# Fetching the residual rows one mix step at a time, and moving the final layernorm and residual add one step later in the mixed tail

A Trainium2 kernel in raw Bass, reviewed for correctness before it was run.

## The reference

~~~python
import numpy as np
import jax
import jax.numpy as jnp
def _softmax(x, axis=-1):
    return jax.nn.softmax(x, axis=axis)
def _gelu(x):
    return jax.nn.gelu(x, approximate=True)
def _silu(x):
    return jax.nn.silu(x)
def _sigmoid(x):
    return jax.nn.sigmoid(x)
def _layernorm(x, axis=-1, eps=1e-05):
    m = jnp.mean(x, axis=axis, keepdims=True)
    v = jnp.var(x, axis=axis, keepdims=True)
    return (x - m) / jnp.sqrt(v + eps)
def _scatter_add(tgt, idx, src, axis=0):
    return tgt.at[idx].add(src)
def _segment_sum(src, seg, n):
    return jax.ops.segment_sum(src, seg, n)
kernel_name = 'mk_sandwich_d1_jaxref_r4_3f0395'
def setup_inputs(seed: int=0):
    np.random.seed(seed)
    _w = jnp.asarray
    def _L0_attn_setup():
        import jax, jax.numpy as jnp
        import numpy as np
        D_MODEL = 256
        N_HEADS = 16
        D_HEAD = D_MODEL // N_HEADS
        SCALE = 1.0 / np.sqrt(D_HEAD).astype(np.float32)
        def _feature_map(x):
            return jax.nn.elu(x) + 1.0
        key = jax.random.key(seed)
        ks = jax.random.split(key, 7)
        b, s = (4, 512)
        w = 1.0 / np.sqrt(D_MODEL).astype(np.float32)
        return {'x': jax.random.normal(ks[0], (b, s, D_MODEL), dtype=jnp.float32), 'Wq': jax.random.normal(ks[1], (D_MODEL, D_MODEL), dtype=jnp.float32) * w, 'Wk': jax.random.normal(ks[2], (D_MODEL, D_MODEL), dtype=jnp.float32) * w, 'Wv': jax.random.normal(ks[3], (D_MODEL, D_MODEL), dtype=jnp.float32) * w, 'Wo': jax.random.normal(ks[4], (D_MODEL, D_MODEL), dtype=jnp.float32) * w, 'Wg': jax.random.normal(ks[5], (N_HEADS, D_MODEL), dtype=jnp.float32) * w, 'bg': jax.random.normal(ks[6], (N_HEADS,), dtype=jnp.float32) * 0.02}
    _L0_attn_in = _L0_attn_setup()
    def _L0_ffn_setup():
        import jax, jax.numpy as jnp
        import numpy as np
        EXPERTS = 8
        TOP_K = 2
        def swiglu(x, w1, w2, w3):
            h = x @ w1
            return h * jax.nn.sigmoid(h) * (x @ w2) @ w3
        key = jax.random.key(seed)
        ks = jax.random.split(key, 9)
        B, S, D = (4, 512, 256)
        H = 2 * D
        s = 0.02
        x = jax.random.normal(ks[0], (B, S, D), dtype=jnp.float32)
        gate_w = jax.random.normal(ks[1], (D, EXPERTS), dtype=jnp.float32) * s
        ew1 = jax.random.normal(ks[2], (EXPERTS, D, H), dtype=jnp.float32) * s
        ew2 = jax.random.normal(ks[3], (EXPERTS, D, H), dtype=jnp.float32) * s
        ew3 = jax.random.normal(ks[4], (EXPERTS, H, D), dtype=jnp.float32) * s
        sw1 = jax.random.normal(ks[5], (D, H), dtype=jnp.float32) * s
        sw2 = jax.random.normal(ks[6], (D, H), dtype=jnp.float32) * s
        sw3 = jax.random.normal(ks[7], (H, D), dtype=jnp.float32) * s
        return {'x': x, 'gate_w': gate_w, 'ew1': ew1, 'ew2': ew2, 'ew3': ew3, 'sw1': sw1, 'sw2': sw2, 'sw3': sw3}
    _L0_ffn_in = _L0_ffn_setup()
    _d = {'L0_attn_x': _L0_attn_in['x'], 'L0_attn_Wq': _L0_attn_in['Wq'], 'L0_attn_Wk': _L0_attn_in['Wk'], 'L0_attn_Wv': _L0_attn_in['Wv'], 'L0_attn_Wo': _L0_attn_in['Wo'], 'L0_attn_Wg': _L0_attn_in['Wg'], 'L0_attn_bg': _L0_attn_in['bg'], 'L0_ffn_gate_w': _L0_ffn_in['gate_w'], 'L0_ffn_ew1': _L0_ffn_in['ew1'], 'L0_ffn_ew2': _L0_ffn_in['ew2'], 'L0_ffn_ew3': _L0_ffn_in['ew3'], 'L0_ffn_sw1': _L0_ffn_in['sw1'], 'L0_ffn_sw2': _L0_ffn_in['sw2'], 'L0_ffn_sw3': _L0_ffn_in['sw3']}
    _x0 = _d['L0_attn_x']
    _d['L0_attn_x'] = jax.random.normal(jax.random.fold_in(jax.random.key(seed), 1), (2, 2048, 256), dtype=_x0.dtype)
    del _x0
    return _d
def reference(L0_attn_x, L0_attn_Wq, L0_attn_Wk, L0_attn_Wv, L0_attn_Wo, L0_attn_Wg, L0_attn_bg, L0_ffn_gate_w, L0_ffn_ew1, L0_ffn_ew2, L0_ffn_ew3, L0_ffn_sw1, L0_ffn_sw2, L0_ffn_sw3):
    def _L0_attn_ref(x, Wq, Wk, Wv, Wo, Wg, bg):
        import jax, jax.numpy as jnp
        import numpy as np
        D_MODEL = 256
        N_HEADS = 16
        D_HEAD = D_MODEL // N_HEADS
        SCALE = 1.0 / np.sqrt(D_HEAD).astype(np.float32)
        def _feature_map(x):
            return jax.nn.elu(x) + 1.0
        b, s, _ = x.shape
        q = (x @ Wq.T).reshape(b, s, N_HEADS, D_HEAD)
        k = (x @ Wk.T).reshape(b, s, N_HEADS, D_HEAD)
        v = (x @ Wv.T).reshape(b, s, N_HEADS, D_HEAD)
        q = _feature_map(q * SCALE)
        k = _feature_map(k)
        gate = jax.nn.sigmoid(x @ Wg.T + bg)
        qt = jnp.moveaxis(q, 1, 0)
        kt = jnp.moveaxis(k, 1, 0)
        vt = jnp.moveaxis(v, 1, 0)
        gt = jnp.moveaxis(gate, 1, 0)
        S0 = jnp.zeros((b, N_HEADS, D_HEAD, D_HEAD), dtype=x.dtype)
        def step(S, inp):
            q_t, k_t, v_t, g_t = inp
            S = g_t[:, :, None, None] * S + k_t[..., :, None] * v_t[..., None, :]
            y_t = jnp.einsum('bhi,bhij->bhj', q_t, S)
            return (S, y_t)
        _, ys = jax.lax.scan(step, S0, (qt, kt, vt, gt))
        y = jnp.moveaxis(ys, 0, 1).reshape(b, s, D_MODEL)
        return y @ Wo.T
    def _L0_ffn_ref(x, gate_w, ew1, ew2, ew3, sw1, sw2, sw3):
        import jax, jax.numpy as jnp
        import numpy as np
        EXPERTS = 8
        TOP_K = 2
        def swiglu(x, w1, w2, w3):
            h = x @ w1
            return h * jax.nn.sigmoid(h) * (x @ w2) @ w3
        B, S, D = x.shape
        gate_out = x @ gate_w
        top_v, top_i = jax.lax.top_k(gate_out, TOP_K)
        masked = jnp.full_like(gate_out, -1e+20)
        bi = jnp.arange(B)[:, None, None]
        si = jnp.arange(S)[None, :, None]
        masked = masked.at[bi, si, top_i].set(top_v)
        probs = jax.nn.softmax(masked, axis=-1)
        chosen = jnp.zeros_like(gate_out, dtype=bool).at[bi, si, top_i].set(True)
        w = jnp.where(chosen, probs, 0.0)
        def one_expert(w1, w2, w3, we):
            return swiglu(x, w1, w2, w3) * we[..., None]
        out = jax.vmap(one_expert, in_axes=(0, 0, 0, 2))(ew1, ew2, ew3, w).sum(0)
        out = out + swiglu(x, sw1, sw2, sw3)
        return out
    x = L0_attn_x
    x = x + _layernorm(_L0_attn_ref(_layernorm(x, axis=-1), L0_attn_Wq, L0_attn_Wk, L0_attn_Wv, L0_attn_Wo, L0_attn_Wg, L0_attn_bg), axis=-1)
    x = x + _layernorm(_L0_ffn_ref(_layernorm(x, axis=-1), L0_ffn_gate_w, L0_ffn_ew1, L0_ffn_ew2, L0_ffn_ew3, L0_ffn_sw1, L0_ffn_sw2, L0_ffn_sw3), axis=-1)
    return x
_drawn_inputs = setup_inputs
def setup_inputs(seed=0):
    import zlib
    import numpy as np
    out = dict(_drawn_inputs(seed))
    spreads = {}
    factors = {'L0_attn_bg': 2.829}
    for name, (base, spread) in spreads.items():
        noise = np.random.default_rng([zlib.crc32(name.encode()), seed]).standard_normal(out[name].shape)
        drawn = base * np.exp(spread * noise) if base else spread * noise
        out[name] = jnp.asarray(drawn.astype(out[name].dtype))
    for name, factor in factors.items():
        out[name] = (out[name] * factor).astype(out[name].dtype)
    return out
~~~

## The kernel before

This version passed the check below.

Parts that the change does not touch are left out, as marked.

~~~python
from contextlib import ExitStack
import concourse.bass as bass
from concourse import mybir
ALU = mybir.AluOpType
ACT = mybir.ActivationFunctionType
F32 = mybir.dt.float32
F16 = mybir.dt.float16
BF16 = mybir.dt.bfloat16
U32 = mybir.dt.uint32
I32 = mybir.dt.int32
AX_X = mybir.AxisListType.X
RMAX = bass.bass_isa.ReduceOp.max
EPS = 1e-5
class Step:
    def __init__(self, half, side, kind=None):
        self.half, self.side, self.kind = half, side, kind
    @staticmethod
    def of(i):
        return Step(i // 2, i % 2)
    def __add__(self, d):
        q = self.side + d
        return Step(self.half + q // 2, q % 2, self.kind)
# ... lines 23 to 25 left out
    @property
    def fixed(self):
        return isinstance(self.half, int)
def due(eng, sem, per, step, k):
    n = step.index * per + k
    if step.fixed and n <= 0:
        return
    eng.wait_ge(sem, n)
def due_dma(eng, sems, step, n=1):
    if step.fixed and step.half < 0:
        return
    eng.wait_ge(sems[step.side], (step.half + 1) * (16 * n))
def sandwich_kernel(nc, x, Wq, Wk, Wv, Wo, Wg, bg, gate_w, ew1, ew2, ew3, sw1, sw2, sw3, out):
    P = 128
    B, SEQ, D = x.shape
    HEADS = Wg.shape[0]
    DH = D // HEADS
    SCALE = float(DH) ** -0.5
    KC = D // P
    GH = P // DH
    GR = HEADS // GH
    SETH = 4
    NS = B * HEADS // SETH
    C = SEQ // P
    TOK = B * SEQ
    E = gate_w.shape[1]
    TOPK = 2
    H = ew1.shape[2]
    HC = H // P
    NE = E + 1
    HEAD = 6
    MW = KC * H
    CAP = TOK + P
    SHARED = E * CAP
    ROWS = SHARED + TOK
    ST = TOK // P
    RT = TOPK * TOK // P + E
    VW = 3 * DH
    NT = ST + RT
    EARLY = 12
    T0 = EARLY + RT
    assert (B, GR, KC, TOPK) == (2, 2, 2, 2) and C % 2 == 0 and HC * D == MW and RT % 2 == 0
    assert EARLY % 4 == 0 and 8 < EARLY < C
    ctx = ExitStack()
    with ctx:
        def sem(name):
            return ctx.enter_context(nc.semaphore(name))
        def sb(name, shape, dt=F32):
            return ctx.enter_context(nc.sbuf_tensor(name, shape, dt))
        xs_d = nc.dram_tensor("xs_scratch", [ROWS, D], F32).ap()
        ys_d = nc.dram_tensor("ys_scratch", [RT * P, D], F32).ap()
        x1_d = nc.dram_tensor("x1_scratch", [TOK, D], F32).ap()
        bank = [ctx.enter_context(nc.psum_tensor(f"bank{n}", [P, 512], F32)) for n in range(8)]
        W = sb("W", [P, NE, 3, MW])
# ... lines 80 to 98 left out
        te_i = sb("te_i", [P, E], I32)
        s_w = [sem(f"s_w_loaded{n}") for n in range(2)]
        s_init = sem("s_init")
        s_vinit = sem("s_vinit")
        dve_chain = sem("dve_chain")
        phase_a = ExitStack()
        def sa(name, shape, dt=F32):
            return phase_a.enter_context(nc.sbuf_tensor(name, shape, dt))
# ... lines 107 to 192 left out
        S = {n: sem(n) for n in names}
        CONSTANTS = 24
        x_loaded = [sem(f"x_loaded{n}") for n in range(2)]
        xr_loaded = [sem(f"xr_loaded{n}") for n in range(2)]
        x1_stored = [sem(f"x1_stored{n}") for n in range(2)]
        xs_stored = [sem(f"xs_stored{n}") for n in range(2)]
        scattered = [sem(f"scattered{n}") for n in range(2)]
        s_total = sem("s_total")
        s_totals = sem("s_totals")
        s_pad = sem("s_pad_rows")
        s_padded = sem("s_padded")
        s_wmax = sem("s_wmax")
        s_wall = sem("s_wmax_all")
        s_scale = sem("s_scale")
        s_tab = sem("s_table")
        x_by_step = x.rearrange("b (c p) d -> c p b d", p=P)
        x1_by_step = x1_d.rearrange("(b c p) d -> c p b d", b=B, p=P)
        xs_by_step = xs_d[SHARED:SHARED + TOK, :].rearrange("(b c p) d -> c p b d", b=B, p=P)
        def settle(eng):
# ... lines 212 to 216 left out
        FIRST, LAST = -1, C
        LOOP = (3, C - 1)
# ... lines 219 to 226 left out
        def has(step):
            return not step.fixed or 0 <= step.index < C
        def sync_a(sp):
            for n, w in enumerate((Wq, Wk, Wv, Wo)):
# ... lines 231 to 239 left out
            def body(i):
# ... lines 241 to 244 left out
                if has(a3):
                    due(sp, S["x1_ready"], 1, a3 + -2, 1)
                    sp.dma_start(x_res[a3.side][:, :, :], x_by_step[a3.index]).then_inc(xr_loaded[a3.side], 16)
                    due(sp, S["x1_ready"], 1, a3, 1)
                    sp.dma_start(x1_by_step[a3.index], x1[a3.side][:, :, :]).then_inc(x1_stored[a3.side], 16)
                    due(sp, S["xn2_ready"], B, a3, B)
                    sp.dma_start(xs_by_step[a3.index], xn2[a3.side][:, :, :]).then_inc(xs_stored[a3.side], 16)
# ... lines 252 to 258 left out
        def scalar_a(act):
            load_experts(act, 0, HEAD)
            act.wait_ge(S["wT_done"], 5)
            for n in range(5):
                act.activation(free2(wT[:, n]), bank[n][:, :], ACT.Copy, scale=SCALE if n == 0 else 1.0)\
                   .then_inc(S["wT_ready"], 1)
            def feature(i, src, done, r_ready, e_ready, used, dst):
                due(act, S[done], 1, i, 1)
                due(act, S["ek_ready" if done == "q_done" else "eq_ready"], 1,
                    i + -1 if done == "q_done" else i, 1)
                act.activation(rneg[:, :], src[:, :], ACT.Relu, scale=-1.0).then_inc(S[r_ready], 1)
                due(act, S[r_ready], 1, i, 1)
                due(act, S[used], 1, i + -1, 1)
                act.activation(dst[:, :], rneg[:, :], ACT.Exp, scale=-1.0).then_inc(S[e_ready], 1)
            def body(i):
                a1, a2, a3 = i + 1, i, i + -1
                if has(a1):
# ... lines 276 to 282 left out
                    for g in range(GR):
                        act.activation(eg[:, g].rearrange("p b t -> p (b t)"), X0[:, g * B * P:(g + 1) * B * P],
                                       ACT.Exp, bias=nbg[:, g:g + 1], scale=-1.0).then_inc(S["eg_ready"], 1)
                if has(a3):
                    due(act, S["xn2T_done"], 1, a3, 1)
# ... lines 288 to 312 left out
        def pool_a(pool):
# ... lines 314 to 364 left out
            def body(i):
# ... lines 366 to 375 left out
                if has(a3):
# ... lines 377 to 383 left out
                    due(pool, S["ln_ready"], B, a3, B)
                    due_dma(pool, xr_loaded, a3)
                    due_dma(pool, x1_stored, a3 + -2)
                    due(pool, S["xn2_ready"], B, a3 + -2, B)
                    pool.tensor_tensor(free2(x1[a3.side][:, :, :]), free2(ln_o[:, :, :]),
# ... lines 389 to 426 left out
                if has(a3):
                    due(pool, S["pos_ready"], 1, a3, 1)
                    due(pool, S["xn2_ready"], B, a3, B)
                    for b in range(B):
                        for k in range(TOPK):
                            settle(pool)
                            pool.indirect_dma_start(
                                xs_d[:, :], bass.IndirectOffsetOnAxis(
                                    ap=posi[a3.side][:, b * TOPK + k:b * TOPK + k + 1], axis=0),
                                xn2[a3.side][:, b, :], None).then_inc(scattered[a3.side], 16)
                if a3.fixed and a3.index == 1:
                    pool.wait_ge(s_wmax, 1)
                    pool.partition_all_reduce(wmax[:, 1, 0:HEAD], wmax[:, 0, 0:HEAD], P, RMAX).then_inc(s_wall, 1)
            run_bodies(pool, body)
            pool.wait_ge(s_pad, 1)
            for e in range(E):
                settle(pool)
                pool.indirect_dma_start(xs_d[:, :], bass.IndirectOffsetOnAxis(ap=pad_row[:, e:e + 1], axis=0),
                                        zrow[:, :], None).then_inc(s_padded, 16)
        def tensor_a(pe):
# ... lines 447 to 499 left out
            def body(i):
# ... lines 501 to 533 left out
                if A1:
                    due(pe, S["xnT_ready"], 1, a1, 1)
                    due(pe, S["ln_ready"], B, a1 + -2, B)
                    if not A3 and a1.index > 0:
                        due(pe, S["v_ready"], B, a1 + -1, B)
                    project(a1, 0, X0, "q_done")
# ... lines 540 to 613 left out
        def scales(link, dve, first, end):
            V = nc.vector
# ... lines 616 to 624 left out
        def vector_a(dve):
            V = nc.vector
# ... lines 627 to 637 left out
            def where(s):
                return s * B // NS, (s % (NS // B)) // (NS // B // GR), s % (GH // SETH)
            chains = {n: sem(f"dve_{n}_chain") for n in ("s1", "so", "s2", "S", "top", "wt", "pos")}
            def stat(i, key, src, st, mv, ready):
                for b in range(B):
# ... lines 643 to 675 left out
            def body(i):
# ... lines 677 to 683 left out
                if A1:
                    due_dma(dve, x_loaded, a1)
                    due(dve, S["rstd1_ready"], 2, a1 + -2, 1)
                    due(dve, S["xn_ready"], B, a1 + -1, B)
# ... lines 688 to 718 left out
                if A3:
                    due(dve, S["rstd2_ready"], 2, a3, 2)
                    due(dve, S["x1_stats"], B, a3, B)
                    due_dma(dve, xs_stored, a3 + -2)
                    due_dma(dve, scattered, a3 + -2, B * TOPK)
                    due(dve, S["xn2T_done"], 1, a3 + -2, 1)
                    normalise(xn2[a3.side], [x1[a3.side][:, b, :] for b in range(B)], mv2, rs2, "xn2_ready")
# ... lines 726 to 784 left out
                if A3:
# ... lines 786 to 790 left out
                    due(dve, c, 3, a3, 2)
                    V.tensor_copy(wts_all[:, bass.ds(a3.index, 1), :, 0], wtmp[:, 1, :].unsqueeze(1)).then_inc(c, 1)
                    V.tensor_tensor(wts_all[:, bass.ds(a3.index, 1), :, 1], wtmp[:, 1, :].unsqueeze(1),
                                    ew[:, :].unsqueeze(1), ALU.mult).then_inc(S["wts_ready"], 1)
                if A2:
                    weigh(a2, 7)
                if A3:
# ... lines 798 to 800 left out
                    N = 3 + B * TOPK
# ... lines 802 to 807 left out
                    for b in range(B):
                        for k in range(TOPK):
                            V.tensor_tensor_reduce(out=oh[:, b, k, :], in0=oh[:, b, k, :], in1=slot[:, b, :],
                                                   scale=1.0, scalar=0.0, op0=ALU.mult, op1=ALU.add,
                                                   accum_out=posf[:, b * TOPK + k:b * TOPK + k + 1]).then_inc(c, 1)
                    due(dve, c, N, a3, 1 + B * TOPK)
                    due_dma(dve, scattered, a3 + -2, B * TOPK)
                    V.tensor_copy(place_all[:, bass.ds(a3.index, 1), :], posf[:, :].unsqueeze(1)).then_inc(c, 1)
                    V.tensor_copy(choice_all[:, bass.ds(a3.index, 1), :].rearrange("p c (b k) -> p (c b) k", b=B),
                                  mif[:, :, 0:TOPK]).then_inc(c, 1)
                    V.tensor_copy(posi[a3.side][:, :], posf[:, :]).then_inc(S["pos_ready"], 1)
                if A2:
# ... lines 820 to 828 left out
                    for b in range(B):
                        for g in range(GR):
                            V.scalar_tensor_tensor(state[:, b, g, :], state[:, b, g, :],
                                                   gam[a2.side][:, g, b, P - 1:P], um[:, b, g, :],
                                                   ALU.mult, ALU.add).then_inc(S["state_ready"], 1)
                if a3.fixed and a3.index == 1:
                    largest(0, HEAD)
            run_bodies(dve, body)
# ... lines 837 to 864 left out
            link(V.tensor_tensor(tg[:, 0], tile_f[:, :].unsqueeze(2).broadcast_to([1, RT, E]),
                                 end.unsqueeze(1).broadcast_to([1, RT, E]), ALU.is_ge))
            link(V.tensor_reduce(tb[:, 0, :], tg[:, 0], AX_X, ALU.add))
            link(V.tensor_tensor(tg[:, 1], tg[:, 0], tiles.unsqueeze(1).broadcast_to([1, RT, E]), ALU.mult))
            link(V.tensor_reduce(tb[:, 1, :], tg[:, 1], AX_X, ALU.add))
            link(V.tensor_tensor(tb[:, 2, :], tile_f[:, :], tb[:, 1, :], ALU.subtract))
            link(V.tensor_scalar(tb[:, 3, :], tb[:, 0, :], float(CAP), None, ALU.mult))
            link(V.scalar_tensor_tensor(tb[:, 4, :], tb[:, 2, :], float(P), tb[:, 3, :], ALU.mult, ALU.add))
            link(V.tensor_scalar(tb[:, 5, :], tb[:, 0, :], float(E), None, ALU.is_lt))
            link(V.tensor_tensor(tb[:, 6, :], tb[:, 4, :], tb[:, 5, :], ALU.mult))
            link(V.tensor_scalar(tb[:, 0, :], tb[:, 0, :], float(E - 1), 1.0, ALU.min, ALU.add))
            link(V.tensor_copy(tab[:, 0, :], tb[:, 0, :]))
            V.tensor_copy(tab[:, 1, :], tb[:, 6, :]).then_inc(s_tab, 1)
        phase_a.close()
        phase_b = ExitStack()
        def sc(name, shape, dt=F32):
            return phase_b.enter_context(nc.sbuf_tensor(name, shape, dt))
        wtmp_b = [sc(f"wtmp_b{n}", [P, MW]) for n in range(2)]
        wtmp_p = sc("wtmp_p", [P, 3, MW])
        xt = [sc(f"xt{n}", [P, D]) for n in range(2)]
        xh = [sc(f"xh{n}", [P, KC, P], F16) for n in range(2)]
        xl = [sc(f"xl{n}", [P, KC, P], F16) for n in range(2)]
        sl = [sc(f"sl{n}", [P, H]) for n in range(2)]
        gg = [sc(f"gg{n}", [P, H]) for n in range(2)]
        gh = [sc(f"gh{n}", [P, HC, P], F16) for n in range(2)]
        gl = [sc(f"gl{n}", [P, HC, P], F16) for n in range(2)]
        yo = [sc(f"yo{n}", [P, D]) for n in range(2)]
        ysh = sc("ysh", [P, ST, D])
        gi = [sc(f"gi{n}", [P, B * TOPK], U32) for n in range(2)]
        ya = [[[sc(f"ya{n}_{b}{k}", [P, D]) for k in range(TOPK)] for b in range(B)] for n in range(2)]
        cmb = [sc(f"cmb{n}", [P, B, D]) for n in range(2)]
        lnc = [sc(f"lnc{n}", [P, B, D]) for n in range(2)]
        x1c = W[:, 1:NE].rearrange("p e m n -> p (e m n)")[:, 0:B * C * D].rearrange(
            "p (b c d) -> p b c d", b=B, c=C)
        stc = [sc(f"stc{n}", [P, B, 6]) for n in range(2)]
        mvc = [sc(f"mvc{n}", [P, B, 2]) for n in range(2)]
        vec = [sc(f"vec{n}", [P, B]) for n in range(2)]
        rsc = [sc(f"rsc{n}", [P, B]) for n in range(2)]
        shiftc = [sc(f"shiftc{n}", [P, B]) for n in range(2)]
        pT, pH1, pH2, pGT, pYB = bank[0], bank[1:3], bank[3:5], bank[5], bank[6:8]
        namesB = ("late_chain pool_split experts_split w_scaled w_high w_low xtT_done xh_ready xl_ready h1_done h2_done"
                  " silu_ready gg_ready ggT_done gh_ready gl_ready y_done yo_ready").split()
        T = {n: sem("b_" + n) for n in namesB}
        xt_loaded = [sem(f"xt_loaded{n}") for n in range(2)]
        yo_stored = [sem(f"yo_stored{n}") for n in range(2)]
        namesC = "gi_ready mix1 mix2 stat1 stats_ready vare vare2 rstd_ready shift_ready lnc_ready oc_ready".split()
        U = {n: sem("c_" + n) for n in namesC}
        x1_loaded = sem("x1_loaded")
        ya_loaded = [sem(f"ya_loaded{n}") for n in range(2)]
        out_stored = sem("out_stored")
        HOOK = (EARLY // 4, EARLY // 2 - 1)
        MIX0 = RT + C + 3
        ENDS = MIX0 + C + 4
        def run_tiles(eng, body, largest_late=None, scale_late=None):
            def turns(first, end, kind):
                with eng.Fori(first, end) as j:
                    body(Step(j, 0, kind))
                    body(Step(j, 1, kind))
            def peeled(first, end):
                for t in range(first, end):
                    body(Step.of(t))
            peeled(-2, 4)
            turns(2, HOOK[0], "early")
            if largest_late:
                largest_late()
            turns(HOOK[0], HOOK[1], "early")
            if scale_late:
                scale_late()
            peeled(EARLY - 2, EARLY + 4)
            turns(EARLY // 2 + 2, T0 // 2 - 1, "routed")
            peeled(T0 - 2, T0 + 2)
            turns(T0 // 2 + 1, MIX0 // 2, "late")
            peeled(MIX0 // 2 * 2, MIX0 // 2 * 2 + 6)
            turns(MIX0 // 2 + 3, NT // 2 - 1, "mixed")
            peeled(NT - 2, ENDS)
        def is_tile(t):
            return not t.fixed or 0 <= t.index < NT
        def is_routed(t):
            return EARLY <= t.index < T0 if t.fixed else t.kind == "routed"
        def chunk(t):
            early = t.index < EARLY if t.fixed else t.kind == "early"
            return t.index if early else t.index - RT
        def is_step(c):
            return 0 <= c.index < C if c.fixed else c.kind == "mixed"
        def entry(eng, row, t, most):
            return eng.value_load(tab[0:1, row, bass.ds(t.index - EARLY, 1)], min_val=0, max_val=most)
        def expert_of(eng, t):
            if not is_routed(t):
                return bass.ds(0, 1)
            if t.fixed and t.index == EARLY:
                eng.wait_ge(s_tab, 1)
            return bass.ds(entry(eng, 0, t, E), 1)
        def sync_b(sp):
            for n in range(2):
                sp.wait_ge(xs_stored[n], 16 * C // 2)
            def body(t):
                if is_tile(t + 2):
                    u = t + 2
                    if is_routed(u):
                        if u.fixed and u.index == EARLY:
                            for n in range(2):
                                sp.wait_ge(scattered[n], 16 * B * TOPK * C // 2)
                            sp.wait_ge(s_padded, 16 * E)
                            sp.wait_ge(s_tab, 1)
                        e, row = entry(sp, 0, u, E), entry(sp, 1, u, SHARED - P)
                        sp.wait_ge(T["experts_split"], e)
                        settle(sp)
                    else:
                        row = chunk(u) * P + SHARED
                    due(sp, T["xtT_done"], 1, t, 1)
                    sp.dma_start(xt[t.side][:, :], xs_d[bass.ds(row, P), :]).then_inc(xt_loaded[t.side], 16)
                u = t + -2
                if is_tile(u) and is_routed(u):
                    due(sp, T["yo_ready"], 1, u, 1)
                    sp.dma_start(ys_d[bass.ds((u.index - EARLY) * P, P), :], yo[u.side][:, :])\
                      .then_inc(yo_stored[u.side], 16)
                if u.fixed and u.index == T0 - 1:
                    for n in range(2):
                        sp.wait_ge(x1_stored[n], 16 * C // 2)
                    for b in range(B):
                        sp.dma_start(x1c[:, b], x1_d[b * SEQ:(b + 1) * SEQ, :].rearrange("(c p) d -> p c d", p=P))\
                          .then_inc(x1_loaded, 16)
                c = t + -(MIX0 + 3)
                if is_step(c):
                    due(sp, U["oc_ready"], 1, c, 1)
                    sp.dma_start(out.rearrange("b (c p) d -> c p b d", p=P)[c.index],
                                 x1c[:, :, bass.ds(c.index, 1), :].rearrange("p b c d -> p (b c) d"))\
                      .then_inc(out_stored, 16)
            run_tiles(sp, body)
            sp.wait_ge(out_stored, 16 * C)
        def tensor_b(pe):
            mm = nc.tensor.matmul
            pe.wait_ge(T["w_low"], 3)
            def turn_x(t):
                due_dma(pe, xt_loaded, t)
                for k in range(KC):
                    last = nc.tensor.transpose(pT[:, k * P:(k + 1) * P], xt[t.side][:, k * P:(k + 1) * P], ident[:, :])
                last.then_inc(T["xtT_done"], 1)
            def turn_g(t):
                due(pe, T["gg_ready"], 1, t, 1)
                for c in range(HC):
                    last = nc.tensor.transpose(pGT[:, c * P:(c + 1) * P], gg[t.side][:, c * P:(c + 1) * P], ident[:, :])
                last.then_inc(T["ggT_done"], 1)
            def hidden(t, e, m, dst, done, between=None):
                n = 0
                for k in range(KC):
                    if k == 1 and between is not None:
                        between()
                    for a, s in ((xh, 0), (xh, 1), (xl, 0)):
                        last = mm(dst[t.side][:, :], a[t.side][:, k, :],
                                  W16[:, e, m, s, k * H:(k + 1) * H], start=(n == 0), stop=(n == 3 * KC - 1))
                        n += 1
                last.then_inc(T[done], 1)
            def project(t, e):
                due(pe, T["gl_ready"], 1, t, 1)
                n = 0
                for c in range(HC):
                    for a, s in ((gh, 0), (gh, 1), (gl, 0)):
                        last = mm(pYB[t.side][:, 0:D], a[t.side][:, c, :],
                                  W16[:, e, 2, s, c * D:(c + 1) * D], start=(n == 0), stop=(n == 3 * HC - 1))
                        n += 1
                last.then_inc(T["y_done"], 1)
            def transposes(t):
                due(pe, T["yo_ready"], 1, t + -4, 1)
                if is_tile(t + -1):
                    turn_g(t + -1)
                if is_tile(t + 1):
                    turn_x(t + 1)
            def body(t):
                if t.fixed and t.index > NT + 1:
                    return
                if is_tile(t):
                    e = expert_of(pe, t)
                if is_tile(t + -2):
                    e_before = expert_of(pe, t + -2)
                if is_tile(t):
                    due(pe, T["xl_ready"], 1, t, 1)
                    hidden(t, e, 0, pH1, "h1_done", between=lambda: transposes(t))
                else:
                    transposes(t)
                if is_tile(t):
                    hidden(t, e, 1, pH2, "h2_done")
                if is_tile(t + -2):
                    project(t + -2, e_before)
            run_tiles(pe, body)
        def scalar_b(act):
            for m in range(3):
                act.wait_ge(T["w_scaled"], m + 1)
                act.activation(W16[:, 0, m, 0, :], wtmp_b[m % 2][:, :], ACT.Copy).then_inc(T["w_high"], 1)
            def body(t):
                if is_tile(t + -1):
                    u = t + -1
                    due(act, T["ggT_done"], 1, u, 1)
                    due(act, T["y_done"], 1, u + -2, 1)
                    act.activation(gh[u.side][:, :, :].rearrange("p c t -> p (c t)"), pGT[:, :], ACT.Copy)\
                       .then_inc(T["gh_ready"], 1)
                if is_tile(t + 1):
                    u = t + 1
                    due(act, T["xtT_done"], 1, u, 1)
                    due(act, T["h2_done"], 1, u + -2, 1)
                    act.activation(xh[u.side][:, :, :].rearrange("p k t -> p (k t)"), pT[:, 0:D], ACT.Copy)\
                       .then_inc(T["xh_ready"], 1)
                if is_tile(t):
                    e = expert_of(act, t)
                    due(act, T["h1_done"], 1, t, 1)
                    due(act, T["gg_ready"], 1, t + -2, 1)
                    act.activation(sl[t.side][:, :], pH1[t.side][:, :], ACT.Silu, scale=w_scale[:, 0, e])\
                       .then_inc(T["silu_ready"], 1)
                if is_tile(t + -2):
                    u = t + -2
                    e = expert_of(act, u)
                    due(act, T["y_done"], 1, u, 1)
                    if is_routed(u):
                        due_dma(act, yo_stored, u + -(EARLY + 2))
                        dst = yo[u.side][:, :]
                    else:
                        dst = ysh[:, bass.ds(chunk(u), 1), :].rearrange("p a d -> p (a d)")
                    act.activation(dst, pYB[u.side][:, 0:D], ACT.Copy, scale=w_scale[:, 2, e])\
                       .then_inc(T["yo_ready"], 1)
                c = t + -MIX0
                if is_step(c):
                    due(act, U["shift_ready"], 1, c, 1)
                    due(act, U["oc_ready"], 1, c + -2, 1)
                    for b in range(B):
                        act.activation(lnc[c.side][:, b, :], cmb[c.side][:, b, :], ACT.Identity,
                                       bias=shiftc[c.side][:, b:b + 1], scale=rsc[c.side][:, b:b + 1])\
                           .then_inc(U["lnc_ready"], 1)
            act.wait_ge(s_scale, 1)
            run_tiles(act, body)
        def vector_b(dve):
            V = nc.vector
            dve.wait_ge(s_scale, 1)
            for m in range(3):
                V.tensor_scalar(wtmp_b[m % 2][:, :], W[:, 0, m, :], w_scale[:, 1, 0:1], None, ALU.mult)\
                 .then_inc(T["w_scaled"], 1)
                dve.wait_ge(T["w_high"], m + 1)
                dve.wait_ge(T["w_scaled"], m + 1)
                V.tensor_tensor(W16[:, 0, m, 1, :], wtmp_b[m % 2][:, :], W16[:, 0, m, 0, :], ALU.subtract)\
                 .then_inc(T["w_low"], 1)
            n = [0]
            def link(ins):
                n[0] += 1
                ins.then_inc(T["late_chain"], 1)
                dve.wait_ge(T["late_chain"], n[0])
            def mix(c):
                due_dma(dve, ya_loaded, c, B * TOPK)
                due(dve, T["yo_ready"], 1, c + (RT + C), 1)
                due(dve, U["lnc_ready"], B, c + -2, B)
                for b in range(B):
                    V.scalar_tensor_tensor(cmb[c.side][:, b, :], ya[c.side][b][0][:, :],
                                           wts_all[:, bass.ds(c.index, 1), b, 0],
                                           ysh[:, bass.ds(c.index + b * C, 1), :].rearrange("p c d -> p (c d)"),
                                           ALU.mult, ALU.add).then_inc(U["mix1"], 1)
                for b in range(B):
                    due(dve, U["mix1"], B, c, b + 1)
                    V.scalar_tensor_tensor(cmb[c.side][:, b, :], ya[c.side][b][1][:, :],
                                           wts_all[:, bass.ds(c.index, 1), b, 1],
                                           cmb[c.side][:, b, :], ALU.mult, ALU.add).then_inc(U["mix2"], 1)
                for b in range(B):
                    due(dve, U["mix2"], B, c, b + 1)
                    V.bn_stats(stc[c.side][:, b, :], cmb[c.side][:, b, :]).then_inc(U["stat1"], 1)
                for b in range(B):
                    due(dve, U["stat1"], B, c, b + 1)
                    if b == 0:
                        due(dve, U["shift_ready"], 1, c + -2, 1)
                    settle(dve)
                    V.bn_aggr(mvc[c.side][:, b, :], stc[c.side][:, b, :]).then_inc(U["stats_ready"], 1)
            def residual(c):
                due(dve, U["lnc_ready"], B, c, B)
                if c.fixed and c.index == 0:
                    dve.wait_ge(x1_loaded, 16 * B)
                x_ = x1c[:, :, bass.ds(c.index, 1), :].rearrange("p b c d -> p (b c) d")
                V.tensor_tensor(x_, lnc[c.side][:, :, :], x_, ALU.add).then_inc(U["oc_ready"], 1)
            def body(t):
                if is_tile(t + -1):
                    u = t + -1
                    due(dve, T["gh_ready"], 1, u, 1)
                    due(dve, T["y_done"], 1, u + -2, 1)
                    V.tensor_tensor(gl[u.side][:, :, :].rearrange("p c t -> p (c t)"), pGT[:, :],
                                    gh[u.side][:, :, :].rearrange("p c t -> p (c t)"), ALU.subtract)\
                     .then_inc(T["gl_ready"], 1)
                if is_tile(t + 1):
                    u = t + 1
                    due(dve, T["xh_ready"], 1, u, 1)
                    due(dve, T["h2_done"], 1, u + -2, 1)
                    V.tensor_tensor(xl[u.side][:, :, :].rearrange("p k t -> p (k t)"), pT[:, 0:D],
                                    xh[u.side][:, :, :].rearrange("p k t -> p (k t)"), ALU.subtract)\
                     .then_inc(T["xl_ready"], 1)
                c = t + -MIX0
                if is_step(c + -1):
                    residual(c + -1)
                if is_step(c):
                    mix(c)
                if is_tile(t):
                    e = expert_of(dve, t)
                    due(dve, T["silu_ready"], 1, t, 1)
                    due(dve, T["h2_done"], 1, t, 1)
                    due(dve, T["ggT_done"], 1, t + -2, 1)
                    V.scalar_tensor_tensor(gg[t.side][:, :], sl[t.side][:, :], w_scale[:, 1, e], pH2[t.side][:, :],
                                           ALU.mult, ALU.mult).then_inc(T["gg_ready"], 1)
            run_tiles(dve, body, largest_late=lambda: largest(HEAD, NE),
                      scale_late=lambda: scales(link, dve, HEAD, NE))
        def pool_b(pool):
            def split(e):
                whole = W[:, e].rearrange("p m n -> p (m n)")
                if e > 1:
                    pool.wait_ge(T["experts_split"], e - 1)
                pool.tensor_tensor(wtmp_p[:, :, :].rearrange("p m n -> p (m n)"), whole,
                                   w_scale[:, 1, e:e + 1].broadcast_to([P, 3 * MW]), ALU.mult).then_inc(T["pool_split"], 1)
                pool.wait_ge(T["pool_split"], 2 * e - 1)
                settle(pool)
                pool.tensor_copy(W16[:, e, :, 0, :], wtmp_p[:, :, :]).then_inc(T["pool_split"], 1)
                pool.wait_ge(T["pool_split"], 2 * e)
                pool.tensor_tensor(W16[:, e, :, 1, :], wtmp_p[:, :, :], W16[:, e, :, 0, :], ALU.subtract)\
                    .then_inc(T["experts_split"], 1)
            pool.wait_ge(s_scale, 1)
            split(1)
            pool.wait_ge(s_wmax, 2)
            pool.partition_all_reduce(wmax[:, 1, HEAD:NE], wmax[:, 0, HEAD:NE], P, RMAX).then_inc(s_wall, 1)
            for e in range(2, HEAD):
                split(e)
            pool.wait_ge(s_scale, 2)
            for e in range(HEAD, NE):
                split(e)
        def pool_c(pool):
            for n in range(2):
                pool.wait_ge(yo_stored[n], 16 * RT // 2)
            def gather(c):
                due_dma(pool, ya_loaded, c + -2, B * TOPK)
                due(pool, U["mix2"], B, c + -2, B)
                settle(pool)
                pool.tensor_copy(gi[c.side][:, :].unsqueeze(1), pos_all[:, bass.ds(c.index, 1), :])\
                    .then_inc(U["gi_ready"], 1)
                due(pool, U["gi_ready"], 1, c, 1)
                for b in range(B):
                    for k in range(TOPK):
                        settle(pool)
                        pool.indirect_dma_start(ya[c.side][b][k][:, :], None, ys_d[:, :], bass.IndirectOffsetOnAxis(
                            ap=gi[c.side][:, b * TOPK + k:b * TOPK + k + 1], axis=0)).then_inc(ya_loaded[c.side], 16)
            def rstd(c):
# ... lines 1205 to 1207 left out
                due(pool, U["vare"], 1, c, 1)
                due(pool, U["lnc_ready"], B, c + -2, B)
                pool.tensor_tensor(rsc[c.side][:, :], vec[c.side][:, :], half_neg[:, 0:B], ALU.pow)\
                    .then_inc(U["rstd_ready"], 1)
                due(pool, U["rstd_ready"], 1, c, 1)
                pool.tensor_tensor(vec[c.side][:, :], mvc[c.side][:, :, 0], rsc[c.side][:, :], ALU.mult)\
                    .then_inc(U["vare2"], 1)
                due(pool, U["vare2"], 1, c, 1)
                settle(pool)
                pool.tensor_scalar(shiftc[c.side][:, :], vec[c.side][:, :], -1.0, None, ALU.mult)\
                    .then_inc(U["shift_ready"], 1)
            def body(c):
                rstd(c)
                if not c.fixed or c.index + 2 < C:
                    gather(c + 2)
            for c in range(2):
# ... lines 1224 to 1254 left out
_INS = ['L0_attn_x', 'L0_attn_Wq', 'L0_attn_Wk', 'L0_attn_Wv', 'L0_attn_Wo', 'L0_attn_Wg', 'L0_attn_bg',
        'L0_ffn_gate_w', 'L0_ffn_ew1', 'L0_ffn_ew2', 'L0_ffn_ew3', 'L0_ffn_sw1', 'L0_ffn_sw2', 'L0_ffn_sw3']
_OUTS = [((2, 2048, 256), 'float32')]
def kernel(**inputs):
# ... lines 1259 to 1264 left out
    for name in _INS:
        a = _np.ascontiguousarray(inputs[name])
        arrays[f"in_{name}_dram"] = a
        args.append(nc.dram_tensor(f"in_{name}_dram", a.shape, _mybir.dt.from_np(a.dtype), kind="ExternalInput").ap())
    for i, (shape, dtype) in enumerate(_OUTS):
        dt = _mybir.dt.from_np(_np.dtype(dtype))
        args.append(nc.dram_tensor(f"out_{i}_dram", shape, dt, kind="ExternalOutput").ap())
# ... lines 1272 to 1275 left out
~~~

## The change

The residual x1 was fetched back from DRAM in two large transfers as soon as the last routed tile was done. It is now fetched one mix step at a time, each transfer issued on the sync queue three bodies before the vector engine adds it, with a pair of semaphores selected by step parity. The scalar engine applies the final layernorm one body later, between the Silu and the output scaling, and the vector engine adds the residual two steps behind the mix. This should spread the DMA traffic over the tail and keep the scalar and vector engines from waiting on the pool engine's rstd chain.

~~~diff
--- before.py
+++ after.py
@@ -908,9 +908,9 @@
         xt_loaded = [sem(f"xt_loaded{n}") for n in range(2)]
         yo_stored = [sem(f"yo_stored{n}") for n in range(2)]
         namesC = "gi_ready mix1 mix2 stat1 stats_ready vare vare2 rstd_ready shift_ready lnc_ready oc_ready".split()
         U = {n: sem("c_" + n) for n in namesC}
-        x1_loaded = sem("x1_loaded")
+        x1_loaded = [sem(f"x1_loaded{n}") for n in range(2)]
         ya_loaded = [sem(f"ya_loaded{n}") for n in range(2)]
         out_stored = sem("out_stored")
         HOOK = (EARLY // 4, EARLY // 2 - 1)
         MIX0 = RT + C + 3
@@ -977,14 +977,16 @@
                 if is_tile(u) and is_routed(u):
                     due(sp, T["yo_ready"], 1, u, 1)
                     sp.dma_start(ys_d[bass.ds((u.index - EARLY) * P, P), :], yo[u.side][:, :])\
                       .then_inc(yo_stored[u.side], 16)
-                if u.fixed and u.index == T0 - 1:
-                    for n in range(2):
-                        sp.wait_ge(x1_stored[n], 16 * C // 2)
-                    for b in range(B):
-                        sp.dma_start(x1c[:, b], x1_d[b * SEQ:(b + 1) * SEQ, :].rearrange("(c p) d -> p c d", p=P))\
-                          .then_inc(x1_loaded, 16)
+                c = t + -(MIX0 + -1)
+                if is_step(c):
+                    if c.fixed and c.index == 0:
+                        sp.wait_ge(T["yo_ready"], T0)
+                        for n in range(2):
+                            sp.wait_ge(x1_stored[n], 16 * C // 2)
+                    sp.dma_start(x1c[:, :, bass.ds(c.index, 1), :].rearrange("p b c d -> p (b c) d"),
+                                 x1_by_step[c.index]).then_inc(x1_loaded[c.side], 16)
                 c = t + -(MIX0 + 3)
                 if is_step(c):
                     due(sp, U["oc_ready"], 1, c, 1)
                     sp.dma_start(out.rearrange("b (c p) d -> c p b d", p=P)[c.index],
@@ -1069,8 +1071,16 @@
                     due(act, T["h1_done"], 1, t, 1)
                     due(act, T["gg_ready"], 1, t + -2, 1)
                     act.activation(sl[t.side][:, :], pH1[t.side][:, :], ACT.Silu, scale=w_scale[:, 0, e])\
                        .then_inc(T["silu_ready"], 1)
+                c = t + -(MIX0 + 1)
+                if is_step(c):
+                    due(act, U["shift_ready"], 1, c, 1)
+                    due(act, U["oc_ready"], 1, c + -2, 1)
+                    for b in range(B):
+                        act.activation(lnc[c.side][:, b, :], cmb[c.side][:, b, :], ACT.Identity,
+                                       bias=shiftc[c.side][:, b:b + 1], scale=rsc[c.side][:, b:b + 1])\
+                           .then_inc(U["lnc_ready"], 1)
                 if is_tile(t + -2):
                     u = t + -2
                     e = expert_of(act, u)
                     due(act, T["y_done"], 1, u, 1)
@@ -1080,16 +1090,8 @@
                     else:
                         dst = ysh[:, bass.ds(chunk(u), 1), :].rearrange("p a d -> p (a d)")
                     act.activation(dst, pYB[u.side][:, 0:D], ACT.Copy, scale=w_scale[:, 2, e])\
                        .then_inc(T["yo_ready"], 1)
-                c = t + -MIX0
-                if is_step(c):
-                    due(act, U["shift_ready"], 1, c, 1)
-                    due(act, U["oc_ready"], 1, c + -2, 1)
-                    for b in range(B):
-                        act.activation(lnc[c.side][:, b, :], cmb[c.side][:, b, :], ACT.Identity,
-                                       bias=shiftc[c.side][:, b:b + 1], scale=rsc[c.side][:, b:b + 1])\
-                           .then_inc(U["lnc_ready"], 1)
             act.wait_ge(s_scale, 1)
             run_tiles(act, body)
         def vector_b(dve):
             V = nc.vector
@@ -1130,10 +1132,9 @@
                     settle(dve)
                     V.bn_aggr(mvc[c.side][:, b, :], stc[c.side][:, b, :]).then_inc(U["stats_ready"], 1)
             def residual(c):
                 due(dve, U["lnc_ready"], B, c, B)
-                if c.fixed and c.index == 0:
-                    dve.wait_ge(x1_loaded, 16 * B)
+                due_dma(dve, x1_loaded, c)
                 x_ = x1c[:, :, bass.ds(c.index, 1), :].rearrange("p b c d -> p (b c) d")
                 V.tensor_tensor(x_, lnc[c.side][:, :, :], x_, ALU.add).then_inc(U["oc_ready"], 1)
             def body(t):
                 if is_tile(t + -1):
@@ -1150,10 +1151,10 @@
                     V.tensor_tensor(xl[u.side][:, :, :].rearrange("p k t -> p (k t)"), pT[:, 0:D],
                                     xh[u.side][:, :, :].rearrange("p k t -> p (k t)"), ALU.subtract)\
                      .then_inc(T["xl_ready"], 1)
                 c = t + -MIX0
-                if is_step(c + -1):
-                    residual(c + -1)
+                if is_step(c + -2):
+                    residual(c + -2)
                 if is_step(c):
                     mix(c)
                 if is_tile(t):
                     e = expert_of(dve, t)
~~~

## The check

The check is the build for the chip, then a run in the instruction-level simulator with its race detector on. The run must end, and the outputs must be finite and agree with the reference within bounds. The ways it can end:

A. it passes
B. a data race: two accesses to the same memory (SBUF, PSUM or DRAM) that nothing orders, a PSUM bank conflict among them
C. a semaphore race: a wait that different increments can meet, or an increment or clear that is not ordered with a wait and can change what the wait sees
D. deadlock or hang: instructions wait on each other for ever, whether the build finds the cycle, the simulator stops, or the run times out
E. NaN or inf turns up in an output or on the way
F. wrong values: finite, but they differ from the reference by more than the check allows
G. a read of memory that was never written or still holds another tile's data, or an access out of bounds
H. the build refuses the kernel: no space, an operand or instruction that the hardware rules do not allow, or a check of the builder such as low-precision accumulation
I. the chip stops the program with an error

## The review, before the run

The constants are C=16, RT=72, EARLY=12, T0=84, NT=104, MIX0=91, ENDS=111. The peeled bodies that matter are 90..95 and 102..110, and the "mixed" loop runs 96..101.

**Step ranges: safe.**
- The load uses c=t-90: 0..5 peeled, 6..11 in the loop, 12..15 at t=102..105.
- The layernorm uses c=t-92 and ends at t=107. The residual uses c=t-93 and ends at t=108. The store uses c=t-94 and ends at t=109.
- The "late" kind makes `is_step` false for t=86..89. All 16 steps run once on each engine.

**x1c over W: safe.** x1c covers 8192 floats of experts 1..3. The old code loaded after `yo_ready` reached 84 (tile 83) and both `x1_stored` reached 128. The new code waits for the same values at c=0 with `sp.wait_ge(T["yo_ready"], T0)`, and program order covers later steps.

**Shapes: safe.** `x1_by_step[c.index]` is [128, 2, 256], as is the x1c slice. The output store and the residual already use that slice form.

**Deadlock: none found.**
- Scalar body t waits for `shift_ready` of t-92. Pool produces it from the mix in vector body t-1, which needs only scalar body t-1 or earlier.
- Its `oc_ready` of t-94 also comes from vector body t-1.
- Vector body t needs `lnc_ready` of t-93, from scalar body t-1, and a load issued in sync body t-3.
- Silu still precedes the new wait.

**Buffers by parity: safe.**
- `cmb` is rewritten after `due(dve, U["lnc_ready"], B, c + -2, B)`.
- `lnc` is rewritten after `due(act, U["oc_ready"], 1, c + -2, 1)`.
- `rsc` and `shiftc` are rewritten after pool's `lnc_ready` wait.

**x1_loaded: least trust.** Load c adds 16 to `x1_loaded[c.side]`. The reader waits with `due_dma(dve, x1_loaded, c)`, that is for (half+1)*16. A partial count on a semaphore surely identifies load c if load c+2 cannot be in flight before that wait has passed.

Load 0 is issued in sync body 90 and load 2 in body 92, both on `x1_loaded[0]`. The vector engine waits for 16 in body 93.

Before load c+2 at t=c+92, sync has these waits:
- `due(sp, U["oc_ready"], 1, c, 1)` in the previous body covers only residual c-3, because within a body the load comes before the store.
- `due(sp, T["xtT_done"], 1, t, 1)` asks for tile c+92, transposed in tensor body c+91 after `gg_ready` of tile c+90. That also reaches only vector body c+90, hence residual c-3.

Neither reaches residual c, nor even c-2. Loads c and c+2 can therefore be outstanding on one semaphore. In bodies 102..105 no tile loads remain, so only the `oc_ready` wait holds sync back.

The Trainium skill's page "DMA: Bandwidth & Descriptors" says a transfer posts its 16 as separate per-engine increments and that completion is not FIFO per issuing engine. Some increments of load 2 can therefore complete the count of 16 while load 0 still has rows outstanding. The same page calls for one semaphore per in-flight slot.

Other paired DMA semaphores keep this rule. An `xt` load waits for `xtT_done` two tiles back. `yo` is rewritten only after `yo_stored`. `gather` waits for `ya_loaded` of c-2. The old `x1_loaded` was waited on only at its full total of 32.

The new loads target disjoint slices, so no buffer reuse forces such a wait, and none was added. A `due_dma(sp, x1_loaded, c + -2)` before the load would order it.

The same gap could be reported as a data race on the x1c slice read by `residual`, but the ambiguous wait is the more direct finding. It would pass only if same-queue DMA completions were taken as ordered.

**Build and numerics:** there is one extra semaphore and some extra address registers on sync. The arithmetic is unchanged.

Chances: A 9%, B 6%, C 78%, D 2%, E 0.5%, F 1%, G 1%, H 2%, I 0.5%.

Forecast: C

## The result

The version failed with a semaphore race.

~~~text
SemaphoreRace: DVE (I-5146) waits for semaphore $215 x1_loaded1 >= 96, which can be met by SP (I-711) (incremented it to 96) and also by SP (I-739) (incremented it to 128): on hardware the wait may pass after either.
~~~

## The repair

A later version passed the same check. Against the failing version:

~~~diff
--- before.py
+++ after.py
@@ -972,31 +972,32 @@
                     else:
                         row = chunk(u) * P + SHARED
                     due(sp, T["xtT_done"], 1, t, 1)
                     sp.dma_start(xt[t.side][:, :], xs_d[bass.ds(row, P), :]).then_inc(xt_loaded[t.side], 16)
                 u = t + -2
                 if is_tile(u) and is_routed(u):
                     due(sp, T["yo_ready"], 1, u, 1)
                     sp.dma_start(ys_d[bass.ds((u.index - EARLY) * P, P), :], yo[u.side][:, :])\
                       .then_inc(yo_stored[u.side], 16)
-                c = t + -(MIX0 + -1)
+                c = t + -(MIX0 + 1)
+                if c.fixed and c.index == 0:
+                    sp.wait_ge(T["yo_ready"], T0)
+                    for n in range(2):
+                        sp.wait_ge(x1_stored[n], 16 * C // 2)
+                if is_step(c) or is_step(c + -2):
+                    due(sp, U["oc_ready"], 1, c + -2, 1)
                 if is_step(c):
-                    if c.fixed and c.index == 0:
-                        sp.wait_ge(T["yo_ready"], T0)
-                        for n in range(2):
-                            sp.wait_ge(x1_stored[n], 16 * C // 2)
                     sp.dma_start(x1c[:, :, bass.ds(c.index, 1), :].rearrange("p b c d -> p (b c) d"),
                                  x1_by_step[c.index]).then_inc(x1_loaded[c.side], 16)
-                c = t + -(MIX0 + 3)
-                if is_step(c):
-                    due(sp, U["oc_ready"], 1, c, 1)
-                    sp.dma_start(out.rearrange("b (c p) d -> c p b d", p=P)[c.index],
-                                 x1c[:, :, bass.ds(c.index, 1), :].rearrange("p b c d -> p (b c) d"))\
+                if is_step(c + -2):
+                    u = c + -2
+                    sp.dma_start(out.rearrange("b (c p) d -> c p b d", p=P)[u.index],
+                                 x1c[:, :, bass.ds(u.index, 1), :].rearrange("p b c d -> p (b c) d"))\
                       .then_inc(out_stored, 16)
             run_tiles(sp, body)
             sp.wait_ge(out_stored, 16 * C)
         def tensor_b(pe):
             mm = nc.tensor.matmul
             pe.wait_ge(T["w_low"], 3)
             def turn_x(t):
                 due_dma(pe, xt_loaded, t)
                 for k in range(KC):
~~~

## Why

**Counting the message out.** `x1_loaded1` serves the odd steps, and each load adds 16. `due_dma` waits for `(step.half + 1) * (16 * n)`, so a wait for 96 means half 5, side 1: step 11. Residual 11 runs in vector body 104, since `residual(c + -2)` gives step t-93. The value 96 is left by load 11 (load c runs in sync body c+90, so body 101, the last of the "mixed" loop). The value 128 is left by the eighth odd load, step 15, in peeled body 105.

**Why load 15 can meet that wait.** The failing version issues a load under `if is_step(c):` and adds no wait after step 0. What holds sync back before load 15 is the store in body 104: `due(sp, U["oc_ready"], 1, c, 1)` with c = 10, which asks for `oc_ready` of 11. That proves residual 10 ran. Residual 11, which contains the wait for 96, need not have started.

Load 13, in body 103, is ordered only after residual 8, through the store of body 102. So loads 11, 13 and 15 can all be adding to one semaphore while the wait for 96 is pending. After loads 1 to 9 the semaphore stands at 80. The wait needs 16 more, and 48 are on offer.

In earlier steps, too, load c+2 is ordered after no residual later than c-3, by the previous store and, up to body 101, by `xtT_done`. The version before had two loads on one semaphore, but waited only for their total, `16 * B`.

**The repair.** Three lines carry it:
- `c = t + -(MIX0 + 1)` moves load c from body c+90 to body c+92.
- `if is_step(c) or is_step(c + -2):` guards a wait that now stands in front of both DMAs.
- `due(sp, U["oc_ready"], 1, c + -2, 1)` makes load c wait for residual c-2.

`oc_ready` is raised by the add in `residual`, which the vector queue runs after `due_dma(dve, x1_loaded, c)`. So when load c is issued, the wait for load c-2 on the same semaphore has already passed. For step 11, load 13 now waits for `oc_ready` of 12, which is residual 11. Load 15 waits for 14.

At most one load per semaphore is unaccounted for, so this cures the fault rather than silencing the check. For steps 0 and 1 `due` returns at once because n is not positive.

The store keeps its body: step `c + -2` is still t-94. Its old `oc_ready` wait is the one now shared, so no new kind of wait appears. The price is that a load is issued one body ahead of its residual instead of three.

The step-0 guard (`yo_ready` and `x1_stored`) moved out of `if is_step(c):` and goes with step 0 from body 90 to body 92; that is incidental. The later layernorm and the later residual stay as they were and are not the cause.

**Not settled.** The message does not show why the tool names load 15 and not load 13, nor why it reports step 11 and not an earlier one. No run shows whether the added wait alone, with loads left at c+90, would pass.

## On a chip

Yes, it could do harm: the Trainium skill's page "DMA: Bandwidth & Descriptors" says each SDMA engine that a transfer uses posts its own +1, and reports stale partitions on trn2 when two DMAs in flight share one semaphore. By the code, fast engines' increments for loads 13 and 15 could fill the count while a slow engine still owes rows of load 11. `residual` would then add expert weights, which `x1c` overlays, to those rows with no error raised; no chip run is shown.

## The review in hindsight

The review was right in letter and cause. The deciding step was to ask, for each load, which residual its earlier sync waits prove: "covers only residual c-3, because within a body the load comes before the store". From that came "Neither reaches residual c, nor even c-2". With c = 13 this says load 15 is not ordered after residual 11, which is the pair in the tool's message. It also picked out bodies 102..105, where only the `oc_ready` wait is left, and load 15 is issued there.

The suggested cure does not match the rule the review itself had set. The review asked that load c+2 not be in flight "before that wait has passed". It then proposed `due_dma(sp, x1_loaded, c + -2)`, which proves only that load c-2 has landed, not that the vector engine has passed its wait. Landing is enough to keep stale rows out, but it falls short of the review's own rule. Whether the detector accepts it is not run. The repair waits on the consumer's progress, here `oc_ready`, as the `xt` load already does with `xtT_done` and `gather` with `mix2`.

## What to carry to other kernels

When one bulk load waited on at its full total becomes a series of loads waited on step by step, find what stops load c+2 from raising the semaphore before the wait for load c has passed. Two semaphores by parity do not suffice if the producer can issue load c+2 while the wait for load c is still pending and nothing but that wait shows that load c has landed. Disjoint destinations make this easy to miss, because no buffer reuse forces a back-wait. A back-wait that serves is one on an increment that the consumer raises after its own wait for the last step that used the same semaphore.
